# A change to a kernel

A Trainium2 kernel in raw Bass. Each change is traced through the code before it is run; then its result is given, and at the end why.

## The inputs

From the reference program:

~~~python
kernel_name = 'mk_flamingo_gated_d1_seqx_r4_3f2243'
~~~

The reference program's inputs, by name, type and shape:

~~~text
x: float32 [8, 112, 512]
ctx_2048: float32 [8, 375, 512]
g_xattn: float32 [1]
g_ffn: float32 [1]
L0_xattn_ln_w: float32 [512]
L0_xattn_ln_b: float32 [512]
L0_xattn_wq: float32 [2048, 512]
L0_xattn_wq_scale: float32 []
L0_xattn_q_in_scale: float32 [512]
L0_xattn_wqx: float32 [2048, 512]
L0_xattn_wqx_scale: float32 []
L0_xattn_qx_in_scale: float32 [512]
L0_xattn_wk: float32 [1024, 512]
L0_xattn_wk_scale: float32 []
L0_xattn_k_in_scale: float32 [512]
L0_xattn_wv: float32 [1024, 512]
L0_xattn_wv_scale: float32 []
L0_xattn_v_in_scale: float32 [512]
L0_xattn_w_kv_x: float32 [2048, 512]
L0_xattn_qln_w: float32 [128]
L0_xattn_qln_b: float32 [128]
L0_xattn_kln_w: float32 [128]
L0_xattn_kln_b: float32 [128]
L0_xattn_qxln_w: float32 [128]
L0_xattn_qxln_b: float32 [128]
L0_xattn_kxln_w: float32 [128]
L0_xattn_kxln_b: float32 [128]
L0_xattn_wproj: float32 [512, 4096]
L0_xattn_proj_w_scale: float32 []
L0_xattn_proj_in_scale: float32 []
L0_xattn_proj_smooth: float32 [4096]
L0_ffn_Wr: float32 [512, 8]
L0_ffn_Wg: float32 [8, 512, 512]
L0_ffn_Wu: float32 [8, 512, 512]
L0_ffn_Wd: float32 [8, 512, 512]
~~~

## The kernel

This version passes the check below. Parts that the changes do not touch are left out, as marked.

~~~python
from contextlib import ExitStack
import concourse.bass as bass
from concourse import mybir
F32 = mybir.dt.float32
F32R = mybir.dt.float32r
BF16 = mybir.dt.bfloat16
U16 = mybir.dt.uint16
U32 = mybir.dt.uint32
ALU = mybir.AluOpType
ACT = mybir.ActivationFunctionType
AX = mybir.AxisListType.X
P = 128
B, T, D = 8, 112, 512
TC, NC = 375, 3
CT = TC // NC
KB = D // P
NH, G, HD = 16, 8, 128
HPG = NH // G
GP = 4
HP = NH // GP
NT = B * T
EX, FF = 8, 512
FB = FF // P
# ... lines 24 to 29 stand in the diff
CQ, CQX, CK, CKX, CVX, CV = 0, 512, 1024, 1280, 1536, 1792
WC = 2048
LNC = 1536
V_LNW, V_LNB, V_SQ, V_SQX, V_SK, V_SV = 0, 4, 8, 12, 16, 20
V_QW, V_QB, V_KW, V_KB, V_QXW, V_QXB, V_KXW, V_KXB = range(24, 32)
NV = 32
S_WQ, S_WQX, S_WK, S_WV, S_PIN, S_PW, S_GX, S_GF = range(8)
# ... lines 37 to 42 stand in the diff
        def ps(ctx, name, shape, dt=F32):
            return ctx.enter_context(nc.psum_tensor(name, shape, dt))
        def sem(ctx, name):
            return ctx.enter_context(nc.semaphore(name))
        vec = sb(top, "vec", [P, NV])
        scal = sb(top, "scal", [P, 8])
        gate = sb(top, "gate", [P, 2])
        proj_scale = sb(top, "proj_scale", [P, 1])
# ... lines 51 to 56 stand in the diff
        with ExitStack() as c:
            xq = sb(c, "xq", [P, 4, KB, NT], BF16)
# ... lines 59 to 61 left out
            weights = CentredWeights(c, sb, sem, w_in, shared, wsc, wmul)
            with ExitStack() as c0:
                quantise_inputs(nc, c0, sb, ps, sem, x, vecs, scalars, smooth, vec, scal, gate,
# ... lines 65 to 82 stand in the diff
        self.raw = shared[:, :].rearrange("p (k n) -> p k n", k=KB)
        self.mean = sb(c, "w_mean", [P, KB, LNC // HD])
# ... lines 85 to 89 left out
    def fetch(self, sp, g, k):
        sp.dma_start(self.raw[:, k, :], self.w_in[g, :, k, :]).then_inc(self.in_done, 16)
    def means(self, v, g, k):
# ... lines 93 to 96 left out
        v.tensor_reduce(mean, self.raw[:, bass.ds(k, 1), 0:LNC].rearrange("p a (h d) -> p (a h) d", d=HD),
                        AX, ALU.add).then_inc(self.sum, 1)
        v.wait_ge(self.sum, 4 * g + k + 1)
        v.tensor_tensor(mean, mean, self.wmul[:, bass.ds(k, 1), :].rearrange("p a b -> p (a b)"),
                        ALU.mult).then_inc(self.mu, 1)
    def centre(self, act, g, k, part):
# ... lines 103 to 106 left out
        for h in range(4 * part, 4 * part + 4):
            cols = self.raw[:, block_k, h * HD:(h + 1) * HD].rearrange("p a b -> p (a b)")
# ... lines 109 to 112 left out
            else:
                act.activation(cols, cols, ACT.Identity, bias=mean)
        if part == 2:
            cols = self.raw[:, block_k, CV:WC].rearrange("p a b -> p (a b)")
            act.activation(cols, cols, ACT.Copy, scale=self.wsc[:, 3, block_k]).then_inc(self.cen, 1)
# ... lines 118 to 139 stand in the diff
    NORMS = []
    for j in range(TJ + LAG):
        if j < TJ:
            NORMS.append((0, j))
# ... lines 144 to 147 left out
    xs = sb(c, "xs", [P, TJ, D])
# ... lines 149 to 161 left out
    const_done = sem(c, "const_done")
    pool_self = sem(c, "pool_self")
# ... lines 164 to 174 left out
    y_done = sem(c, "y_done")
# ... lines 176 to 189 left out
    def _(pool):
# ... lines 191 to 194 left out
        pool.affine_select(out=ident[:, :], in_=ident[:, :], compare_op=ALU.not_equal, fill=1.0,
                           base=0, pattern=[[-1, P]], channel_multiplier=1).then_inc(const_done, 1)
# ... lines 197 to 203 left out
    def _(act):
# ... lines 205 to 219 left out
        for n in range(4):
            if n >= 2:
                act.wait_ge(round_done, n - 1)
            for k in range(KB):
                last = act.activation(yq[:, n % 2, k, :], hT[:, k, :], ACT.Copy, scale=inv[:, n, k:k + 1])
# ... lines 225 to 243 left out
    def _(v):
        count = [0]
        def link(ins):
            count[0] += 1
            ins.then_inc(dve, 1)
            v.wait_ge(dve, count[0])
# ... lines 250 to 267 left out
        for n in range(4):
            last = v.tensor_scalar(wsc[:, n, :], vec[:, V_SQ + 4 * n:V_SQ + 4 * n + 4],
                                   scal[:, S_WQ + n:S_WQ + n + 1], None, ALU.mult)
        link(last)
        for n, (lo, hi) in enumerate(((0, 4), (4, 8), (8, 10))):
            last = v.tensor_scalar(wmul[:, :, lo:hi], wsc[:, n, :].unsqueeze(2).to_broadcast([P, KB, hi - lo]),
                                   -1.0 / HD, None, ALU.mult)
        v.memset(wmul[:, :, 10:12], -1.0 / HD)
        for col in (V_KW, V_KB, V_KXW, V_KXB):
            last = v.tensor_scalar(vec[:, col:col + 1], vec[:, col:col + 1], SCALE, None, ALU.mult)
# ... lines 278 to 283 left out
        for n in range(4):
            v.wait_ge(y_done, n + 1)
            round_fp8(v, link, flat(xq[:, n, :, :]), flat(yq[:, n % 2, :, :]), flat(ye[:, :, :]),
                      flat(ysum[:, :, :])).then_inc(round_done, 1)
def flat(ap):
    return ap.rearrange("p a b -> p (a b)")
def round_fp8(v, link, out, y, e, total):
    link(v.tensor_scalar(y, y, FP8_MAX, -FP8_MAX, ALU.min, ALU.max))
    link(v.tensor_scalar(e.bitcast(U16), y.bitcast(U16), 0x7F80, None, ALU.bitwise_and))
    link(v.tensor_scalar(e, e, 2.0 ** -6, 1.5 * 2.0 ** 4, ALU.max, ALU.mult))
    link(v.tensor_tensor(total, y, e, ALU.add))
    return v.tensor_tensor(out, total, e, ALU.subtract)
# ... lines 296 to 302 stand in the diff
    smg = sb(c, "smg", [P, 8])
    c_raw = sb(c, "c_raw", [P, NC, KB, CT])
# ... lines 305 to 358 left out
    ex_done = sem(c, "ex_done")
# ... lines 360 to 386 left out
    def _(sp):
        def load_w(gp):
            for k in range(KB):
                sp.wait_ge(wl_done[k], gp + 1)
                sp.wait_ge(wh_done, 4 * gp + k + 1)
                weights.fetch(sp, gp, k)
# ... lines 393 to 396 left out
        def store(st):
            sp.wait_ge(ct_done, st + 1)
            sp.dma_start(catd[st], cat[:, :]).then_inc(cat_out, 16)
        sp.sem_inc(cat_out, 16)
        for gp in range(GP):
            s0 = gp * B
            for b in range(2):
                for k in range(NC):
# ... lines 405 to 410 stand in the diff
                for k in range(KB):
                    sp.wait_ge(wl_done[k], GP + 1)
                    sp.wait_ge(wh_done, 4 * GP + k + 1)
                for n in range(4):
                    sp.dma_start(shared[:, n * D:(n + 1) * D], wproj[0, n]).then_inc(wp_load[n], 16)
                sp.wait_ge(cat_out, 16 * (B + 1))
                sp.dma_start(cat_tile(shared), catd[0:B].rearrange("b p n -> p b n")
                             ).then_inc(cat_load[0], 16)
            with sp.Fori(2, B) as b:
                for k in range(NC):
                    load_c(s0 + b, b, k)
                store(s0 + b - 2)
        store(GP * B - 2)
        store(GP * B - 1)
# ... lines 425 to 430 stand in the diff
        pool.sem_inc(rs_done, 6)
        def rstd(s, j):
            rows, lo, hi = STAT[j]
            pool.wait_ge(rd_done, 6 * (s + 1) + j + 1)
            pool.tensor_tensor(va[0:rows, lo:hi], ss[0:rows, lo:hi], epst[0:rows, lo:hi],
                               ALU.add).then_inc(va_done, 1)
# ... lines 437 to 440 left out
        def c_low(s, k):
            pool.wait_ge(ch_done, 3 * (s + 1) + k + 1)
            pool.wait_ge(pj_rdy, 6 * s + 4 + k)
            pool.tensor_tensor(flat(c_lo[:, k, :, :]), flat(c_raw[:, k, :, :]),
                               flat(c_hi[:, k, :, :]).bitcast(F32), ALU.subtract).then_inc(cl_done, 1)
        def w_low(g, k):
            pool.wait_ge(wh_done, 4 * (g + 1) + k + 1)
            pool.tensor_tensor(w_lo[:, k, :], w_raw[:, k, :], w_hi[:, k, :].bitcast(F32),
                               ALU.subtract).then_inc(wl_done[k], 1)
# ... lines 450 to 463 left out
    def _(act):
# ... lines 465 to 478 left out
        def take(s, j, par):
            bank = p_proj[:, j % 2, :]
            act.wait_ge(pj_rdy, 6 * (s + 1) + j + 1)
            act.wait_ge(tr_rdy, 10 * s + (j + 1 if j < 3 else 5))
            if j < 2:
                act.activation((nq, nqx)[j][0:T, :], bank[0:T, :], ACT.Copy)
                n, rows = 512, T
            elif j == 2:
                act.wait_ge(ou_rdy, 2 * s)
                act.activation(nk[0:T, :], bank[0:T, 0:256], ACT.Copy)
                act.activation(val[0:T, par, :], bank[0:T, 256:512], ACT.Copy)
                n, rows = 256, T
            else:
                act.activation(nkx[0:CT, j - 3, :], bank[0:CT, 0:256], ACT.Copy)
                act.activation(valx[0:CT, par, j - 3, :], bank[0:CT, 256:512], ACT.Copy)
                n, rows = 256, CT
            act.wait_ge(rd_done, 6 * (s + 1) + j - 1)
            act.activation(sq[0:rows, j % 2, 0:n], bank[0:rows, 0:n], ACT.Square,
                           scale=float(HD) ** -0.5).then_inc(pj_done, 1)
        def turned(t, n):
# ... lines 499 to 503 left out
            dst = (qT[:, :], qxT[:, :], kT[:, :], kxT[:, 0, :], kxT[:, 1, :])[n]
# ... lines 505 to 507 left out
        def exp_self(t):
# ... lines 509 to 511 left out
            for h in range(HP):
                last = act.activation(pself[0:T, h, :], p_self[0:T, h * T:(h + 1) * T], ACT.Exp,
# ... lines 514 to 675 left out
    def _(v):
# ... lines 677 to 695 left out
        def inputs(s, b):
            v.wait_ge(pj_rdy, 6 * s + 3)
            for n in range(4):
                last = v.tensor_copy(xqs[:, n, :, :], xq[:, n, :, bass.ds(b * T, T)])
            last.then_inc(xqs_done, 1)
        def sums(s, j):
            rows, lo, hi = STAT[j]
# ... lines 703 to 707 left out
        def scale(s, j):
            rows, lo, hi = STAT[j]
# ... lines 710 to 825 left out
        with v.Fori(0, 3) as i:
            s = s0 + 2 * i
            step(s + 1, 2 * i + 2, s, None, False, None)
            step(s + 2, 2 * i + 3, s + 1, None, False, None)
        step(s0 + 7, None, s0 + 6, None, False, None)
# ... lines 831 to 838 stand in the diff
    w_lo = sb(c, "p_lo", [P, 2, D], F32R)
# ... lines 840 to 846 stand in the diff
    shift = sb(c, "shift", [P, TJ])
    acc = ps(c, "p_acc", [P, TJ, D])
# ... lines 849 to 854 left out
    x1_done = sem(c, "x1_done")
# ... lines 856 to 858 left out
    rstd_pow = sem(c, "rstd_pow")
    rstd_done = sem(c, "rstd_done1")
# ... lines 861 to 867 stand in the diff
    def _(sp):
        def load_cat(i, r):
            sp.dma_start(cat[r], catd[(2 * i + r) * B:(2 * i + r + 1) * B].rearrange("b p n -> p b n")
                         ).then_inc(cat_load[r], 16)
        def load_w(i, n):
            sp.wait_ge(hi_done, N * (i + 1) + n - 3)
            sp.wait_ge(lo_done, N * (i + 1) + n - 3)
            sp.dma_start(w_raw[:, n % 4, :], wproj[2 * i + n // NB, n % NB]).then_inc(w_load[n % 4], 16)
        load_cat(0, 1)
# ... lines 877 to 884 stand in the diff
                load_cat(1, n // NB)
            load_w(1, n)
            if n == NB:
                for m in range(3):
                    ffn.fetch(sp, W, 0, m)
    @block.gpsimd
    def _(pool):
        for j in range(TJ):
            one = slice(j, j + 1)
            pool.wait_ge(stat_done, j + 1)
            pool.tensor_tensor(rstd[:, one], mv[:, j, 1:2], mhalf[:, 0:1], ALU.pow).then_inc(rstd_pow, 1)
            pool.wait_ge(rstd_pow, j + 1)
            pool.tensor_tensor(shift[:, one], mv[:, j, 0:1], rstd[:, one], ALU.mult).then_inc(rstd_done, 1)
# ... lines 898 to 905 stand in the diff
                act.wait_ge(mm_done, N * (i + 1) + n - 1)
                act.activation(w_hi[:, n % 2, :], w_raw[:, n % 4, :], ACT.Copy).then_inc(hi_done, 1)
        ffn.high(act, 0, 0)
        ffn.high(act, 0, 1)
        for j in range(TJ):
            act.wait_ge(rstd_done, j + 1)
            act.activation(xs[:, j, :], x1[:, j, :], ACT.Identity, bias=shift[:, j:j + 1],
                           scale=rstd[:, j:j + 1]).then_inc(norm_done, 1)
        for n in range(2 * KB):
            k, (lo, hi) = n % KB, GROUP[n // KB]
# ... lines 916 to 922 stand in the diff
        def ready(i, n):
            pe.wait_ge(hi_done, N * (i + 1) + n + 1)
            pe.wait_ge(lo_done, N * (i + 1) + n + 1)
            pe.wait_ge(cr_done, N * (i + 1) + n + 1)
        def block_of(n, j, first=False, last=False):
# ... lines 928 to 939 left out
        for j in range(TJ):
            block_of(N - 2, j)
            block_of(N - 1, j, last=True).then_inc(acc_done, 1)
        pe.wait_ge(x1_done, 2)
        for n in range(2 * KB):
# ... lines 945 to 951 stand in the diff
            t.then_inc(tr_done, 1)
    @block.vector
# ... lines 954 to 961 stand in the diff
                v.wait_ge(cat_load[r], 16 * (i + 1))
# ... lines 963 to 966 left out
                v.tensor_tensor(w_lo[:, n % 2, :], w_raw[:, n % 4, :], w_hi[:, n % 2, :].bitcast(F32),
                                ALU.subtract).then_inc(lo_done, 1)
        ffn.low(v, 0, 0)
        ffn.low(v, 0, 1)
        v.wait_ge(x_in, 16)
        for j in range(TJ + 2):
# ... lines 973 to 979 stand in the diff
            if j >= 2:
                v.wait_ge(bn_done, j - 1)
                v.bn_aggr(mv[:, j - 2, :], st[:, j - 2, :]).then_inc(ag_done, 1)
# ... lines 983 to 1146 stand in the diff
            ins.then_inc(dve, 1)
            v.wait_ge(dve, count[0])
        def route():
            v.wait_ge(lg_rdy, 1)
            lp = p_lg[:, 0:TJ * EX].rearrange("p (b e) -> p b e", e=EX)
            link(v.tensor_reduce(m1[:, :], lp, AX, ALU.max))
            v.tensor_tensor(lg[:, :, :], lp, m1[:, :].unsqueeze(2).to_broadcast([P, TJ, EX]),
                            ALU.subtract).then_inc(lg_cen, 1)
            v.wait_ge(ex_done, 1)
            link(v.tensor_reduce(m1[:, :], pr[:, :, :], AX, ALU.add))
            link(v.reciprocal(m1[:, :], m1[:, :]))
            link(v.tensor_tensor(pr[:, :, :], pr[:, :, :], m1[:, :].unsqueeze(2).to_broadcast([P, TJ, EX]),
                                 ALU.mult))
            for j in range(TJ):
                last = v.max(top[:, j, :], pr[:, j, :])
            link(last)
            for j in range(TJ):
# ... lines 1164 to 1208 stand in the diff
    from concourse.bass_utils import run_bass_kernel_spmd
    a = {k: np.asarray(v) for k, v in inputs.items()}
    L = "L0_xattn_"
# ... lines 1212 to 1224 left out
    order = (1, 2, 0, 3)
    wproj = a[L + "wproj"].T.reshape(2, GP, 2, HPG, P, D).transpose(*order, 4, 5).reshape(GP, 8, P, D)
# ... lines 1227 to 1235 left out
    for name, v in arrays.items():
        v = np.ascontiguousarray(v)
        feed[f"in_{name}"] = v
        args.append(nc.dram_tensor(f"in_{name}", v.shape, mybir.dt.from_np(v.dtype), kind="ExternalInput").ap())
# ... lines 1240 to 1243 left out
~~~

## The check

Each version is built for the chip and then run in the instruction-level simulator with its race detector on. The run must end, and the outputs must be finite and agree with the reference within bounds. A version can fail by a data race, a semaphore race, a deadlock, NaN or inf, wrong values, a read of memory that it has not written, or a refusal by the build. The simulator fills memory that was never written with NaN and refuses most reads of bytes that still belong to an earlier tile.

## Change 1, to the kernel above

~~~diff
--- before.py
+++ after.py
@@ -24,6 +24,8 @@
 HALF = NT // 2
 TJ = NT // P
 GROUP = ((0, 4), (4, TJ))
+TI = 2 * TJ + EX - 1
+SLOTS = (EX + 1) * NT
 EPS = 1e-5
 SCALE = float(HD) ** -0.5
 FP8_MAX = 448.0
@@ -37,6 +39,7 @@
 def transformer_block(nc, x, ctxT, vecs, scalars, smooth, w_in, wproj, Wr, Wg, Wu, Wd, out):
     catd = nc.dram_tensor("cat_scratch", (GP * B, P, 8 * T), BF16)
     cat_w = catd.ap() if hasattr(catd, "ap") else catd
+    rows = nc.dram_tensor("expert_rows", (SLOTS, D), F32).ap()
     with ExitStack() as top:
         def sb(ctx, name, shape, dt=F32):
             return ctx.enter_context(nc.sbuf_tensor(name, shape, dt))
@@ -51,6 +54,9 @@
         ident = sb(top, "ident", [P, P])
         mhalf = sb(top, "mhalf", [P, 16])
         epst = sb(top, "epst", [P, 16])
+        zero = sb(top, "zero", [P, D])
+        zero_done = sem(top, "zero_done")
+        cleared = sem(top, "cleared")
         shared = sb(top, "shared", [P, KB * WC])
         wp_load = [sem(top, f"wp_load{r}") for r in range(4)]
         cat_load = [sem(top, f"cat_load{r}") for r in range(2)]
@@ -65,18 +71,18 @@
                                 proj_scale, ident, mhalf, epst, xq, smi, weights)
             with ExitStack() as c1:
                 attention(nc, c1, sb, ps, sem, ctxT, wproj, cat_w, vec, ident, mhalf, epst, xq, smi,
-                          weights, shared, wp_load, cat_load)
+                          weights, shared, wp_load, cat_load, rows, zero, zero_done, cleared)
         with ExitStack() as c:
             x1 = sb(c, "x1", [P, TJ, D])
-            xT = sb(c, "xT", [P, KB, NT])
-            xhi = sb(c, "xhi", [P, KB, NT], F32R)
-            xlo = sb(c, "xlo", [P, KB, NT], F32R)
+            wr = sb(c, "wr", [P, KB, EX])
+            wr_in = sem(c, "wr_in")
             ffn = SplitWeights(c, sb, sem)
             with ExitStack() as c2:
-                projection(nc, c2, sb, ps, sem, x, wproj, cat_w, (Wg, Wu, Wd), ident, mhalf,
-                           proj_scale, x1, xT, xhi, xlo, shared, wp_load, cat_load, ffn)
+                projection(nc, c2, sb, ps, sem, x, wproj, cat_w, (Wg, Wu, Wd), Wr, ident, mhalf,
+                           proj_scale, x1, wr, wr_in, shared, wp_load, cat_load, ffn)
             with ExitStack() as c3:
-                experts(nc, c3, sb, ps, sem, Wr, (Wg, Wu, Wd), gate, x1, xT, xhi, xlo, ffn, out)
+                experts(nc, c3, sb, ps, sem, (Wg, Wu, Wd), gate, ident, x1, wr, wr_in, shared, ffn,
+                        rows, cleared, out)
 class CentredWeights:
     def __init__(self, c, sb, sem, w_in, shared, wsc, wmul):
         self.w_in, self.wsc, self.wmul = w_in, wsc, wmul
@@ -118,22 +124,30 @@
 class SplitWeights:
     def __init__(self, c, sb, sem):
         self.raw = [sb(c, f"raw_{n}", [P, KB, FF]) for n in "gud"]
-        self.hi = [sb(c, f"hi_{n}", [P, KB, FF], F32R) for n in "gud"]
-        self.lo = [sb(c, f"lo_{n}", [P, KB, FF], F32R) for n in "gud"]
+        self.hi = [[sb(c, f"hi_{n}0", [P, KB, FF], F32R)] for n in "gud"]
+        self.lo = [[sb(c, f"lo_{n}0", [P, KB, FF], F32R)] for n in "gud"]
         self.load = [sem(c, f"load_{n}") for n in "gud"]
         self.h_done = [sem(c, f"hi_done_{n}") for n in "gud"]
         self.l_done = [sem(c, f"lo_done_{n}") for n in "gud"]
+    def second_slot(self, c, sb):
+        for n, name in enumerate("gud"):
+            self.hi[n].append(sb(c, f"hi_{name}1", [P, KB, FF], F32R))
+            self.lo[n].append(sb(c, f"lo_{name}1", [P, KB, FF], F32R))
     def fetch(self, sp, W, e, n):
-        sp.dma_start(self.raw[n][:, :, :], W[n][e].rearrange("(k p) f -> p k f", p=P)
-                     ).then_inc(self.load[n], 16)
-    def high(self, act, e, n):
-        act.wait_ge(self.load[n], 16 * (e + 1))
-        act.activation(flat(self.hi[n][:, :, :]), flat(self.raw[n][:, :, :]), ACT.Copy
+        which = W[n][e] if isinstance(e, int) else W[n][bass.ds(e, 1)].rearrange("a k f -> (a k) f")
+        sp.dma_start(self.raw[n][:, :, :], which.rearrange("(k p) f -> p k f", p=P)).then_inc(self.load[n], 16)
+    def high(self, act, i, n):
+        act.wait_ge(self.load[n], 16 * (i + 1))
+        act.activation(flat(self.hi[n][i % 2][:, :, :]), flat(self.raw[n][:, :, :]), ACT.Copy
                        ).then_inc(self.h_done[n], 1)
-    def low(self, v, e, n):
-        v.wait_ge(self.h_done[n], e + 2)
-        v.tensor_tensor(flat(self.lo[n][:, :, :]), flat(self.raw[n][:, :, :]),
-                        flat(self.hi[n][:, :, :]).bitcast(F32), ALU.subtract).then_inc(self.l_done[n], 1)
+    def low(self, eng, i, n):
+        eng.wait_ge(self.h_done[n], i + 1)
+        eng.tensor_tensor(flat(self.lo[n][i % 2][:, :, :]), flat(self.raw[n][:, :, :]),
+                          flat(self.hi[n][i % 2][:, :, :]).bitcast(F32), ALU.subtract).then_inc(self.l_done[n], 1)
+def normed_rows(shared):
+    return shared[:, KB * WC - TJ * D:].rearrange("p (j d) -> p j d", j=TJ)
+def normed_channels(shared):
+    return shared[:, 0:KB * NT].rearrange("p (k n) -> p k n", k=KB)
 def quantise_inputs(nc, c, sb, ps, sem, x, vecs, scalars, smooth, vec, scal, gate, proj_scale,
                     ident, mhalf, epst, xq, smi, weights):
     LAG = 3
@@ -296,7 +310,7 @@
 def cat_tile(shared):
     return shared[:, 4 * D:4 * D + B * 4 * T].bitcast(BF16).rearrange("p (b n) -> p b n", b=B)
 def attention(nc, c, sb, ps, sem, ctxT, wproj, catd, vec, ident, mhalf, epst, xq, smi,
-              weights, shared, wp_load, cat_load):
+              weights, shared, wp_load, cat_load, rows, zero, zero_done, cleared):
     w_raw, w_cen = weights.raw, weights.cen
     w_hi = sb(c, "w_hi", [P, KB, WC], F32R)
     w_lo = sb(c, "w_lo", [P, KB, WC], F32R)
@@ -405,6 +419,11 @@
                     load_c(s0 + b, b, k)
                 if gp > 0:
                     store(s0 + b - 2)
+            if gp == 0:
+                sp.wait_ge(zero_done, 1)
+                for e in range(EX + 1):
+                    sp.dma_start(rows[e * NT:(e + 1) * NT, :].rearrange("(j p) d -> p j d", p=P),
+                                 zero[:, :].unsqueeze(1).to_broadcast([P, TJ, D])).then_inc(cleared, 16)
             if gp + 1 < GP:
                 load_w(gp + 1)
             else:
@@ -425,6 +444,7 @@
         sp.wait_ge(cat_out, 16 * (GP * B + 1))
     @block.gpsimd
     def _(pool):
+        pool.memset(zero[:, :], 0.0).then_inc(zero_done, 1)
         pool.sem_inc(cl_done, 3)
         pool.sem_inc(wl_done[KB - 1], 1)
         pool.sem_inc(va_done, 6)
@@ -831,8 +851,8 @@
         step(None, None, s0 + 7, None, False, None)
 STAT = ((T, 0, 4), (T, 4, 8), (T, 8, 10), (CT, 10, 12), (CT, 12, 14), (CT, 14, 16))
 TURNED = (HP * T, HP * T, 2 * T, TC, TC)
-def projection(nc, c, sb, ps, sem, x, wproj, catd, W, ident, mhalf, proj_scale,
-               x1, xT, xhi, xlo, shared, w_load, cat_load, ffn):
+def projection(nc, c, sb, ps, sem, x, wproj, catd, W, Wr, ident, mhalf, proj_scale,
+               x1, wr, wr_in, shared, w_load, cat_load, ffn):
     NB = 8
     w_raw = shared[:, 0:4 * D].rearrange("p (r d) -> p r d", r=4)
     w_hi = sb(c, "p_hi", [P, 2, D], F32R)
@@ -840,7 +860,8 @@
     odd = sb(c, "p_cat", [P, B, NB * T], BF16)
     cat = (cat_tile(shared), odd[:, :, :])
     catr = sb(c, "p_catr", [P, 2, NT], F32R)
-    xs = sb(c, "xs1", [P, TJ, D])
+    xs = normed_rows(shared)
+    xT = normed_channels(shared)
     st = sb(c, "st1", [P, TJ, 6])
     mv = sb(c, "mv1", [P, TJ, 2])
     rstd = sb(c, "rstd1", [P, TJ])
@@ -861,7 +882,6 @@
     norm_done = sem(c, "norm_done1")
     tr_done = sem(c, "tr_done1")
     xT_done = sem(c, "xT_done")
-    xh_done = sem(c, "xh_done")
     block = c.enter_context(nc.Block())
     N = 2 * NB
     @block.sync
@@ -877,8 +897,9 @@
         for n in range(4, N):
             load_w(0, n)
             if n == 7:
-                sp.dma_start(xs[:, :, :], x.rearrange("b t d -> (b t) d").rearrange("(j p) d -> p j d", p=P)
+                sp.dma_start(x1[:, :, :], x.rearrange("b t d -> (b t) d").rearrange("(j p) d -> p j d", p=P)
                              ).then_inc(x_in, 16)
+                sp.dma_start(wr[:, :, :], Wr.rearrange("(k p) e -> p k e", p=P)).then_inc(wr_in, 16)
         for n in range(N):
             if n % NB == 0:
                 sp.wait_ge(cr_done, N + NB * (n // NB + 1))
@@ -898,8 +919,6 @@
     @block.scalar
     def _(act):
         act.sem_inc(hi_done, N)
-        for n in range(3):
-            act.sem_inc(ffn.h_done[n], 1)
         with act.Fori(0, GP // 2) as i:
             for n in range(N):
                 act.wait_ge(w_load[n % 4], 64 * i + 16 * (n // 4 + 1))
@@ -916,7 +935,6 @@
             cols = slice(lo * P, hi * P)
             act.wait_ge(tr_done, n + 1)
             act.activation(xT[:, k, cols], acc[:, n % 2, 0:(hi - lo) * P], ACT.Copy).then_inc(xT_done, 1)
-            act.activation(xhi[:, k, cols], acc[:, n % 2, 0:(hi - lo) * P], ACT.Copy).then_inc(xh_done, 1)
     @block.tensor
     def _(pe):
         pe.sem_inc(mm_done, N)
@@ -945,7 +963,7 @@
             k, (lo, hi) = n % KB, GROUP[n // KB]
             pe.wait_ge(norm_done, hi)
             if n >= 2:
-                pe.wait_ge(xh_done, n - 1)
+                pe.wait_ge(xT_done, n - 1)
             for j in range(lo, hi):
                 t = pe.transpose(acc[:, n % 2, (j - lo) * P:(j - lo + 1) * P], xs[:, j, k * P:(k + 1) * P],
                                  ident[:, :])
@@ -954,8 +972,6 @@
     def _(v):
         v.sem_inc(lo_done, N)
         v.sem_inc(cr_done, N)
-        for n in range(3):
-            v.sem_inc(ffn.l_done[n], 1)
         with v.Fori(0, GP // 2) as i:
             for n in range(N):
                 r, j = n // NB, n % NB
@@ -973,7 +989,7 @@
             if j < TJ:
                 v.wait_ge(acc_done, j + 1)
                 v.scalar_tensor_tensor(out=x1[:, j, :], in0=acc[:, j, :], scalar=proj_scale[:, 0:1],
-                                       in1=xs[:, j, :], op0=ALU.mult, op1=ALU.add).then_inc(x1_done, 1)
+                                       in1=x1[:, j, :], op0=ALU.mult, op1=ALU.add).then_inc(x1_done, 1)
             if 1 <= j <= TJ:
                 v.wait_ge(x1_done, j)
                 v.bn_stats(st[:, j - 1, :], x1[:, j - 1, :]).then_inc(bn_done, 1)
@@ -983,164 +999,280 @@
                 v.wait_ge(ag_done, j - 1)
                 v.tensor_scalar(mv[:, j - 2, 0:1], mv[:, j - 2, 0:1], -1.0, None, ALU.mult)
                 v.tensor_scalar(mv[:, j - 2, 1:2], mv[:, j - 2, 1:2], EPS, None, ALU.add).then_inc(stat_done, 1)
-        for n in range(2 * KB):
-            k, (lo, hi) = n % KB, GROUP[n // KB]
-            cols = slice(lo * P, hi * P)
-            v.wait_ge(xh_done, n + 1)
-            v.tensor_tensor(xlo[:, k, cols], xT[:, k, cols], xhi[:, k, cols].bitcast(F32), ALU.subtract)
-def experts(nc, c, sb, ps, sem, Wr, W, gate, x1, xT, xhi, xlo, ffn, out):
+def experts(nc, c, sb, ps, sem, W, gate, ident, x1, wr, wr_in, shared, ffn, rows, cleared, out):
+    ffn.second_slot(c, sb)
     hi, lo, h_done, l_done = ffn.hi, ffn.lo, ffn.h_done, ffn.l_done
-    sg = sb(c, "sg", [P, 2, HALF])
-    hf = sb(c, "hf", [P, 2, HALF])
-    hhi = sb(c, "hhi", [P, FB, NT], F32R)
-    hlo = sb(c, "hlo", [P, FB, NT], F32R)
-    ce = sb(c, "ce", [P, TJ])
-    coef = sb(c, "coef", [P, TJ, EX])
-    wr = sb(c, "wr", [P, KB, EX])
+    xs, xT = normed_rows(shared), normed_channels(shared)
+    back = shared[:, 0:2 * TJ * D].rearrange("p (n d) -> p n d", n=2 * TJ)
     lg = sb(c, "lg", [P, TJ, EX])
     pr = sb(c, "pr", [P, TJ, EX])
     m1 = sb(c, "m1", [P, TJ])
     top = sb(c, "top", [P, TJ, EX])
     idx = sb(c, "idx", [P, TJ, EX], U32)
     idf = sb(c, "idf", [P, TJ, EX])
-    iota = sb(c, "iota", [P, EX])
-    sel = sb(c, "sel", [P, TJ, EX])
-    pg = ps(c, "pg", [P, 2, 512])
-    pu = ps(c, "pu", [P, 2, 512])
-    pd = ps(c, "pd", [P, 2, 512])
+    one_hot = sb(c, "one_hot", [P, 2, TJ, EX])
+    chosen = sb(c, "chosen", [P, TJ, EX], BF16)
+    place = sb(c, "place", [P, TJ, EX])
+    picked = sb(c, "picked", [P, 2, TJ, EX])
+    slot_f = sb(c, "slot_f", [P, 2, TJ])
+    slot = sb(c, "slot", [P, 2, TJ], U32)
+    full = sb(c, "full", [P, EX, TJ])
+    n_tiles = sb(c, "n_tiles", [P, EX])
+    upto = sb(c, "upto", [P, EX, EX])
+    end = sb(c, "end", [P, EX])
+    past = sb(c, "past", [P, TI, EX])
+    before = sb(c, "before", [P, TI, EX])
+    of_tile = sb(c, "of_tile", [P, 2, TI])
+    tab = sb(c, "tab", [P, 2, TI], U32)
+    expert_no = sb(c, "expert_no", [P, EX])
+    expert_row = sb(c, "expert_row", [P, EX])
+    tile_no = sb(c, "tile_no", [P, TI])
+    tile_row = sb(c, "tile_row", [P, TI])
+    block_row = sb(c, "block_row", [P, TJ])
+    le = sb(c, "le", [P, EX, EX])
+    tri = sb(c, "tri", [P, P])
+    tri_bf = sb(c, "tri_bf", [P, P], BF16)
+    ones_bf = sb(c, "ones_bf", [P, P], BF16)
+    xr = sb(c, "xr", [P, 2, D])
+    xh = sb(c, "xh", [P, 2, KB, P], F32R)
+    xl = sb(c, "xl", [P, 2, KB, P], F32R)
+    sg = sb(c, "sg", [P, FF])
+    hf = sb(c, "hf", [P, FF])
+    hh = sb(c, "hh", [P, FB, P], F32R)
+    hl = sb(c, "hl", [P, FB, P], F32R)
+    y = sb(c, "y", [P, 2, D])
+    pg = ps(c, "pg", [P, 512])
+    pu = ps(c, "pu", [P, 512])
+    pd = ps(c, "pd", [P, 512])
+    p_x = ps(c, "p_x", [P, 512])
+    p_h = ps(c, "p_h", [P, 512])
     p_lg = ps(c, "p_lg", [P, 512])
-    gu_rdy = sem(c, "gu_rdy")
+    p_rank = ps(c, "p_rank", [P, 512])
+    p_count = ps(c, "p_count", [P, 512])
+    const_done = sem(c, "const_done2")
+    pool_self = sem(c, "pool_self2")
+    lg_rdy = sem(c, "lg_rdy")
+    lg_cen = sem(c, "lg_cen")
+    ex_done = sem(c, "lg_exp")
+    chosen_done = sem(c, "chosen_done")
+    rank_rdy = sem(c, "rank_rdy")
+    slot_done = sem(c, "slot_done")
+    tab_done = sem(c, "tab_done")
+    scattered = sem(c, "scattered")
+    dve = sem(c, "dve_chain2")
+    xr_in = [sem(c, f"xr_in{r}") for r in range(2)]
+    tx_rdy = sem(c, "tx_rdy")
+    xh_done = sem(c, "xh_done")
+    xl_done = sem(c, "xl_done")
+    g_rdy = sem(c, "g_rdy")
+    u_rdy = sem(c, "u_rdy")
     sg_done = sem(c, "sg_done")
-    hm_done = sem(c, "hm_done")
+    hf_done = sem(c, "hf_done")
+    th_rdy = sem(c, "th_rdy")
     hh_done = sem(c, "hh_done")
     hl_done = sem(c, "hl_done")
     dn_rdy = sem(c, "dn_rdy")
-    ac_done = sem(c, "ac_done")
-    ce_done = sem(c, "ce_done")
+    y_done = sem(c, "y_done2")
+    y_out = [sem(c, f"y_out{r}") for r in range(2)]
+    fetched = [sem(c, f"fetched{n}") for n in range(2 * TJ)]
+    x2_done = sem(c, "x2_done")
     stored = sem(c, "stored")
-    wr_in = sem(c, "wr_in")
-    iota_done = sem(c, "iota_done")
-    lg_rdy = sem(c, "lg_rdy")
-    lg_cen = sem(c, "lg_cen")
-    ex_done = sem(c, "lg_exp")
-    dve = sem(c, "dve_chain2")
     block = c.enter_context(nc.Block())
     tokens = out.rearrange("b t d -> (b t) d")
     @block.sync
     def _(sp):
-        sp.dma_start(wr[:, :, :], Wr.rearrange("(k p) e -> p k e", p=P)).then_inc(wr_in, 16)
-        with sp.Fori(1, EX) as e:
-            for n in range(3):
-                sp.wait_ge(h_done[n], e + 1)
-                sp.wait_ge(l_done[n], e + 1)
-                ffn.fetch(sp, W, e, n)
+        sp.wait_ge(tab_done, 1)
+        def expert_of(i):
+            return sp.value_load(tab[0:1, 1, i:i + 1], min_val=0, max_val=EX - 1)
+        def row_of(i):
+            return sp.value_load(tab[0:1, 0, i:i + 1], min_val=0, max_val=SLOTS - P)
+        def load_rows(i, row):
+            if i >= 2:
+                sp.wait_ge(tx_rdy, i - 1)
+            sp.dma_start(xr[:, i % 2, :], rows[bass.ds(row, P), :]).then_inc(xr_in[i % 2], 16)
+        def load_w(i, n, e):
+            sp.wait_ge(h_done[n], i)
+            sp.wait_ge(l_done[n], i)
+            ffn.fetch(sp, W, e, n)
+        def store(i, row):
+            sp.wait_ge(y_done, i + 1)
+            sp.dma_start(rows[bass.ds(row, P), :], y[:, i % 2, :]).then_inc(y_out[i % 2], 16)
+        e = expert_of(1)
+        load_w(1, 0, e)
+        load_w(1, 1, e)
+        at = {0: row_of(0), 1: row_of(1)}
+        sp.wait_ge(scattered, 16 * 2 * TJ)
+        load_rows(0, at[0])
+        load_rows(1, at[1])
+        for i in range(TI):
+            if i + 1 < TI:
+                load_w(i + 1, 2, e)
+            if i + 2 < TI:
+                e = expert_of(i + 2)
+                load_w(i + 2, 0, e)
+                at[i + 2] = row_of(i + 2)
+                load_rows(i + 2, at[i + 2])
+                load_w(i + 2, 1, e)
+            if i >= 1:
+                store(i - 1, at.pop(i - 1))
+        store(TI - 1, at.pop(TI - 1))
         for j in range(TJ):
-            sp.wait_ge(ac_done, TJ * EX + j + 1)
+            sp.wait_ge(x2_done, 2 * j + 2)
             sp.dma_start(tokens[j * P:(j + 1) * P, :], x1[:, j, :]).then_inc(stored, 16)
         sp.wait_ge(stored, 16 * TJ)
     @block.gpsimd
     def _(pool):
-        pool.iota(iota[:, :], pattern=[[1, EX]], base=0, channel_multiplier=0,
-                  allow_small_or_imprecise_dtypes=True).then_inc(iota_done, 1)
+        pool.iota(expert_no[:, :], pattern=[[1, EX]], base=0, channel_multiplier=0,
+                  allow_small_or_imprecise_dtypes=True).then_inc(pool_self, 1)
+        pool.iota(expert_row[:, :], pattern=[[NT, EX]], base=0, channel_multiplier=0,
+                  allow_small_or_imprecise_dtypes=True).then_inc(pool_self, 1)
+        pool.iota(tile_no[:, :], pattern=[[1, TI]], base=0, channel_multiplier=0,
+                  allow_small_or_imprecise_dtypes=True).then_inc(pool_self, 1)
+        pool.iota(tile_row[:, :], pattern=[[P, TI]], base=0, channel_multiplier=0,
+                  allow_small_or_imprecise_dtypes=True).then_inc(pool_self, 1)
+        pool.iota(block_row[:, :], pattern=[[P, TJ]], base=0, channel_multiplier=0,
+                  allow_small_or_imprecise_dtypes=True).then_inc(pool_self, 1)
+        pool.memset(le[:, :, :], 1.0).then_inc(pool_self, 1)
+        pool.memset(tri[:, :], 1.0).then_inc(pool_self, 1)
+        pool.memset(ones_bf[:, :], 1.0).then_inc(pool_self, 1)
+        pool.wait_ge(pool_self, 8)
+        pool.affine_select(out=le[:, :, :], in_=le[:, :, :], compare_op=ALU.is_ge, fill=0.0, base=0,
+                           pattern=[[1, EX], [-1, EX]], channel_multiplier=0).then_inc(pool_self, 1)
+        pool.affine_select(out=tri[:, :], in_=tri[:, :], compare_op=ALU.is_gt, fill=0.0, base=0,
+                           pattern=[[1, P]], channel_multiplier=-1).then_inc(pool_self, 1)
+        pool.wait_ge(pool_self, 10)
+        pool.tensor_copy(tri_bf[:, :], tri[:, :]).then_inc(const_done, 1)
+        pool.wait_ge(cleared, 16 * (EX + 1))
+        pool.wait_ge(slot_done, 1)
+        for j in range(TJ):
+            for r in range(2):
+                pool.indirect_dma_start(
+                    out=rows[:, :], out_offset=bass.IndirectOffsetOnAxis(ap=slot[:, r, j:j + 1], axis=0),
+                    in_=xs[:, j, :], in_offset=None).then_inc(scattered, 16)
+        for i in range(1, TI):
+            if i >= 2:
+                pool.wait_ge(u_rdy, i - 1)
+            ffn.low(pool, i, 1)
+        for r in range(2):
+            pool.wait_ge(y_out[r], 16 * ((TI + 1 - r) // 2))
+        for j in range(TJ):
+            for r in range(2):
+                pool.indirect_dma_start(
+                    out=back[:, 2 * j + r, :], out_offset=None, in_=rows[:, :],
+                    in_offset=bass.IndirectOffsetOnAxis(ap=slot[:, r, j:j + 1], axis=0)
+                ).then_inc(fetched[2 * j + r], 16)
     @block.scalar
     def _(act):
-        act.sem_inc(sg_done, 8)
-        act.sem_inc(hh_done, 8)
-        def split(e, n):
-            if n < 2:
-                act.wait_ge(gu_rdy, 8 * e + 8)
-            else:
-                act.wait_ge(dn_rdy, TJ * e + TJ)
-            ffn.high(act, e, n)
-        def silu(e, m):
-            act.wait_ge(gu_rdy, 8 * (e + 1) + m + 1)
-            act.wait_ge(hm_done, 8 * (e + 1) + m - 1)
-            act.activation(sg[:, m % 2, :], pg[:, m % 2, 0:HALF], ACT.Silu).then_inc(sg_done, 1)
-        def high(e, m):
-            act.wait_ge(hm_done, 8 * (e + 1) + m + 1)
-            act.wait_ge(dn_rdy, TJ * e + TJ)
-            act.activation(hhi[:, m % FB, m // FB * HALF:(m // FB + 1) * HALF], hf[:, m % 2, :],
-                           ACT.Copy).then_inc(hh_done, 1)
-        def expert(e, first=False, last=False):
-            silu(e, 0)
-            split(e, 2)
-            for m in range(1, 8):
-                high(e, m - 1)
-                silu(e, m)
-            high(e, 7)
-            if first:
-                act.wait_ge(lg_cen, 1)
-                act.activation(pr[:, :, :], lg[:, :, :], ACT.Exp).then_inc(ex_done, 1)
-            if not last:
-                split(e + 1, 0)
-                split(e + 1, 1)
-        expert(0, first=True)
-        with act.Fori(1, EX - 1) as e:
-            expert(e)
-        expert(EX - 1, last=True)
+        act.wait_ge(lg_cen, 1)
+        act.activation(pr[:, :, :], lg[:, :, :], ACT.Exp).then_inc(ex_done, 1)
+        def rows_high(i):
+            act.wait_ge(tx_rdy, i + 1)
+            if i >= 2:
+                act.wait_ge(u_rdy, i - 1)
+            act.activation(flat(xh[:, i % 2, :, :]), p_x[:, :], ACT.Copy).then_inc(xh_done, 1)
+        def inner_high(i):
+            act.wait_ge(th_rdy, i + 1)
+            if i >= 1:
+                act.wait_ge(dn_rdy, i)
+            act.activation(flat(hh[:, :, :]), p_h[:, :], ACT.Copy).then_inc(hh_done, 1)
+        def take(i):
+            act.wait_ge(dn_rdy, i + 1)
+            if i >= 2:
+                act.wait_ge(y_out[i % 2], 16 * (i // 2))
+            act.activation(y[:, i % 2, :], pd[:, :], ACT.Copy).then_inc(y_done, 1)
+        rows_high(0)
+        for i in range(TI):
+            if i >= 1:
+                inner_high(i - 1)
+            if i >= 2:
+                act.wait_ge(dn_rdy, i - 1)
+            ffn.high(act, i, 2)
+            act.wait_ge(g_rdy, i + 1)
+            if i >= 1:
+                act.wait_ge(hf_done, i)
+            act.activation(sg[:, :], pg[:, :], ACT.Silu).then_inc(sg_done, 1)
+            if i + 1 < TI:
+                if i >= 1:
+                    act.wait_ge(g_rdy, i)
+                ffn.high(act, i + 1, 0)
+                rows_high(i + 1)
+                if i >= 1:
+                    act.wait_ge(u_rdy, i)
+                ffn.high(act, i + 1, 1)
+            if i >= 1:
+                take(i - 1)
+        inner_high(TI - 1)
+        take(TI - 1)
     @block.tensor
     def _(pe):
-        pe.sem_inc(gu_rdy, 8)
-        pe.sem_inc(dn_rdy, TJ)
-        def expert(e, first=False):
-            for m in range(8):
-                f, h = m % FB, m // FB
-                if m == 0:
-                    for n in range(2):
-                        pe.wait_ge(h_done[n], e + 2)
-                        pe.wait_ge(l_done[n], e + 2)
-                pe.wait_ge(hm_done, 8 * (e + 1) + m - 1)
-                for n, bank in ((0, pg), (1, pu)):
-                    for i in range(3 * KB):
-                        k = i // 3
-                        w, a = ((hi, xhi), (hi, xlo), (lo, xhi))[i % 3]
-                        mm = pe.matmul(bank[:, m % 2, 0:HALF], w[n][:, k, f * P:(f + 1) * P],
-                                       a[:, k, h * HALF:(h + 1) * HALF], start=(i == 0), stop=(i == 3 * KB - 1))
-                mm.then_inc(gu_rdy, 1)
-            if first:
-                pe.wait_ge(wr_in, 16)
-                for j in range(TJ):
-                    for k in range(KB):
-                        mm = pe.matmul(p_lg[:, j * EX:(j + 1) * EX], xT[:, k, j * P:(j + 1) * P], wr[:, k, :],
-                                       start=(k == 0), stop=(k == KB - 1))
-                mm.then_inc(lg_rdy, 1)
-            pe.wait_ge(h_done[2], e + 2)
-            pe.wait_ge(l_done[2], e + 2)
-            for j in range(TJ):
-                if j == 0:
-                    pe.wait_ge(hl_done, 8 * (e + 1) + FB)
-                elif (j + 1) * P > HALF >= j * P:
-                    pe.wait_ge(hl_done, 8 * (e + 1) + 2 * FB)
-                pe.wait_ge(ac_done, TJ * (e + 1) + j - 1)
-                for i in range(3 * FB):
-                    k = i // 3
-                    a, w = ((hhi, hi), (hhi, lo), (hlo, hi))[i % 3]
-                    mm = pe.matmul(pd[:, j % 2, :], a[:, k, j * P:(j + 1) * P], w[2][:, k, :],
-                                   start=(i == 0), stop=(i == 3 * FB - 1))
-                mm.then_inc(dn_rdy, 1)
-        expert(0, first=True)
-        with pe.Fori(1, EX) as e:
-            expert(e)
+        pe.wait_ge(wr_in, 16)
+        for j in range(TJ):
+            for k in range(KB):
+                mm = pe.matmul(p_lg[:, j * EX:(j + 1) * EX], xT[:, k, j * P:(j + 1) * P], wr[:, k, :],
+                               start=(k == 0), stop=(k == KB - 1))
+        mm.then_inc(lg_rdy, 1)
+        pe.wait_ge(const_done, 1)
+        pe.wait_ge(chosen_done, 1)
+        for j in range(TJ):
+            pe.matmul(p_count[:, 0:EX], ones_bf[:, :], chosen[:, j, :], start=(j == 0), stop=(j == TJ - 1))
+        ranks = p_rank[:, 0:TJ * EX].rearrange("p (j e) -> p j e", e=EX)
+        pe.matmul(p_rank[:, 0:TJ * EX], tri_bf[:, :], flat(chosen[:, :, :]), start=True, stop=False,
+                  skip_group_check=True)
+        for j in range(TJ - 1):
+            mm = pe.matmul(ranks[:, j + 1:TJ, :], ones_bf[:, :],
+                           chosen[:, j, :].unsqueeze(1).to_broadcast([P, TJ - 1 - j, EX]),
+                           start=False, stop=(j == TJ - 2), skip_group_check=True)
+        mm.then_inc(rank_rdy, 1)
+        def turn_rows(i):
+            pe.wait_ge(xr_in[i % 2], 16 * (i // 2 + 1))
+            if i >= 1:
+                pe.wait_ge(xl_done, i)
+            for k in range(KB):
+                mm = pe.transpose(p_x[:, k * P:(k + 1) * P], xr[:, i % 2, k * P:(k + 1) * P], ident[:, :])
+            mm.then_inc(tx_rdy, 1)
+        def up(i, n):
+            bank, done = ((pg, g_rdy), (pu, u_rdy))[n]
+            pe.wait_ge(h_done[n], i + 1)
+            pe.wait_ge(l_done[n], i + 1)
+            if i >= 1:
+                pe.wait_ge((sg_done, hf_done)[n], i)
+            for m in range(3 * KB):
+                k = m // 3
+                a, w = ((xh, hi), (xh, lo), (xl, hi))[m % 3]
+                mm = pe.matmul(bank[:, :], a[:, i % 2, k, :], w[n][i % 2][:, k, :],
+                               start=(m == 0), stop=(m == 3 * KB - 1))
+            mm.then_inc(done, 1)
+        def down(i):
+            pe.wait_ge(h_done[2], i + 1)
+            pe.wait_ge(l_done[2], i + 1)
+            pe.wait_ge(hl_done, i + 1)
+            if i >= 1:
+                pe.wait_ge(y_done, i)
+            for m in range(3 * FB):
+                k = m // 3
+                a, w = ((hh, hi), (hh, lo), (hl, hi))[m % 3]
+                mm = pe.matmul(pd[:, :], a[:, k, :], w[2][i % 2][:, k, :],
+                               start=(m == 0), stop=(m == 3 * FB - 1))
+            mm.then_inc(dn_rdy, 1)
+        turn_rows(0)
+        for i in range(TI):
+            pe.wait_ge(xh_done, i + 1)
+            pe.wait_ge(xl_done, i + 1)
+            up(i, 0)
+            up(i, 1)
+            if i + 1 < TI:
+                turn_rows(i + 1)
+            if i >= 1:
+                down(i - 1)
+            pe.wait_ge(hf_done, i + 1)
+            if i >= 1:
+                pe.wait_ge(hl_done, i)
+            for k in range(FB):
+                mm = pe.transpose(p_h[:, k * P:(k + 1) * P], hf[:, k * P:(k + 1) * P], ident[:, :])
+            mm.then_inc(th_rdy, 1)
+        down(TI - 1)
     @block.vector
     def _(v):
-        v.sem_inc(hm_done, 8)
-        v.sem_inc(hl_done, 8)
-        v.sem_inc(ac_done, TJ)
-        def product(e, m):
-            v.wait_ge(sg_done, 8 * (e + 1) + m + 1)
-            v.wait_ge(hh_done, 8 * (e + 1) + m - 1)
-            v.tensor_tensor(hf[:, m % 2, :], sg[:, m % 2, :], pu[:, m % 2, 0:HALF], ALU.mult).then_inc(hm_done, 1)
-        def low(e, m):
-            v.wait_ge(hh_done, 8 * (e + 1) + m + 1)
-            cols = slice(m // FB * HALF, (m // FB + 1) * HALF)
-            v.tensor_tensor(hlo[:, m % FB, cols], hf[:, m % 2, :], hhi[:, m % FB, cols].bitcast(F32),
-                            ALU.subtract).then_inc(hl_done, 1)
-        def add(e, j):
-            v.wait_ge(dn_rdy, TJ * (e + 1) + j + 1)
-            if j == 0:
-                v.wait_ge(ce_done, e + 1)
-            v.scalar_tensor_tensor(out=x1[:, j, :], in0=pd[:, j % 2, :], scalar=ce[:, j:j + 1],
-                                   in1=x1[:, j, :], op0=ALU.mult, op1=ALU.add).then_inc(ac_done, 1)
         count = [0]
         def link(ins):
             count[0] += 1
@@ -1164,45 +1296,94 @@
                 last = v.max_index(idx[:, j, :], top[:, j, :], pr[:, j, :])
             link(last)
             link(v.tensor_copy(idf[:, :, :], idx[:, :, :]))
+            v.wait_ge(const_done, 1)
+            no = expert_no[:, :].unsqueeze(1).to_broadcast([P, TJ, EX])
+            for r in range(2):
+                last = v.tensor_tensor(one_hot[:, r, :, :], no,
+                                       idf[:, :, r].unsqueeze(2).to_broadcast([P, TJ, EX]), ALU.is_equal)
+            link(last)
+            v.tensor_tensor(chosen[:, :, :], one_hot[:, 0, :, :], one_hot[:, 1, :, :],
+                            ALU.add).then_inc(chosen_done, 1)
+        def tiles():
+            v.wait_ge(rank_rdy, 1)
+            link(v.tensor_tensor(full[:, :, :], p_count[:, 0:EX].unsqueeze(2).to_broadcast([P, EX, TJ]),
+                                 block_row[:, :].unsqueeze(1).to_broadcast([P, EX, TJ]), ALU.is_gt))
+            link(v.tensor_reduce(n_tiles[:, :], full[:, :, :], AX, ALU.add))
+            link(v.tensor_scalar(n_tiles[:, 0:1], n_tiles[:, 0:1], 1.0, None, ALU.max))
+            link(v.tensor_tensor(upto[:, :, :], n_tiles[:, :].unsqueeze(1).to_broadcast([P, EX, EX]),
+                                 le[:, :, :], ALU.mult))
+            link(v.tensor_reduce(end[:, :], upto[:, :, :], AX, ALU.add))
+            link(v.tensor_tensor(past[:, :, :], end[:, :].unsqueeze(1).to_broadcast([P, TI, EX]),
+                                 tile_no[:, :].unsqueeze(2).to_broadcast([P, TI, EX]), ALU.is_le))
+            v.tensor_reduce(of_tile[:, 1, :], past[:, :, :], AX, ALU.add)
+            link(v.tensor_tensor(before[:, :, :], past[:, :, :],
+                                 n_tiles[:, :].unsqueeze(1).to_broadcast([P, TI, EX]), ALU.mult))
+            link(v.tensor_reduce(of_tile[:, 0, :], before[:, :, :], AX, ALU.add))
+            link(v.scalar_tensor_tensor(out=of_tile[:, 0, :], in0=of_tile[:, 0, :], scalar=-float(P),
+                                        in1=tile_row[:, :], op0=ALU.mult, op1=ALU.add))
+            link(v.scalar_tensor_tensor(out=of_tile[:, 0, :], in0=of_tile[:, 1, :], scalar=float(NT),
+                                        in1=of_tile[:, 0, :], op0=ALU.mult, op1=ALU.add))
+            link(v.tensor_scalar(of_tile[:, 1, :], of_tile[:, 1, :], EX - 1.0, None, ALU.min))
+            v.tensor_copy(tab[:, :, :], of_tile[:, :, :]).then_inc(tab_done, 1)
+        def slots():
+            link(v.tensor_tensor(place[:, :, :], p_rank[:, 0:TJ * EX].rearrange("p (b e) -> p b e", e=EX),
+                                 expert_row[:, :].unsqueeze(1).to_broadcast([P, TJ, EX]), ALU.add))
+            for r in range(2):
+                last = v.tensor_tensor(picked[:, r, :, :], one_hot[:, r, :, :], place[:, :, :], ALU.mult)
+            link(last)
+            link(v.tensor_reduce(slot_f[:, :, :], picked[:, :, :, :], AX, ALU.add))
+            v.tensor_copy(slot[:, :, :], slot_f[:, :, :]).then_inc(slot_done, 1)
+        def gates():
             link(v.tensor_tensor(m1[:, :], top[:, :, 0], top[:, :, 1], ALU.add))
             link(v.reciprocal(m1[:, :], m1[:, :]))
             link(v.tensor_scalar(m1[:, :], m1[:, :], gate[:, 1:2], None, ALU.mult))
             link(v.tensor_tensor(top[:, :, :], top[:, :, :], m1[:, :].unsqueeze(2).to_broadcast([P, TJ, EX]),
                                  ALU.mult))
-            v.wait_ge(iota_done, 1)
-            io = iota[:, :].unsqueeze(1).to_broadcast([P, TJ, EX])
-            for r, dst in ((0, coef), (1, sel)):
-                link(v.tensor_tensor(dst[:, :, :], io, idf[:, :, r].unsqueeze(2).to_broadcast([P, TJ, EX]),
-                                     ALU.is_equal))
-                link(v.tensor_tensor(dst[:, :, :], dst[:, :, :],
-                                     top[:, :, r].unsqueeze(2).to_broadcast([P, TJ, EX]), ALU.mult))
-            link(v.tensor_tensor(coef[:, :, :], coef[:, :, :], sel[:, :, :], ALU.add))
-        def expert(e, first=False, last=False):
-            product(e, 0)
-            ffn.low(v, e, 2)
-            for m in range(1, 8):
-                low(e, m - 1)
-                product(e, m)
-            low(e, 7)
-            if first:
-                route()
-            v.wait_ge(ac_done, TJ * e + TJ)
-            v.tensor_copy(ce[:, :], coef[:, :, bass.ds(e, 1)].rearrange("p j e -> p (j e)")
-                          ).then_inc(ce_done, 1)
-            add(e, 0)
-            add(e, 1)
-            if not last:
-                ffn.low(v, e + 1, 0)
-            add(e, 2)
-            add(e, 3)
-            if not last:
-                ffn.low(v, e + 1, 1)
-            for j in range(4, TJ):
-                add(e, j)
-        expert(0, first=True)
-        with v.Fori(1, EX - 1) as e:
-            expert(e)
-        expert(EX - 1, last=True)
+        def rows_low(i):
+            v.wait_ge(xh_done, i + 1)
+            if i >= 2:
+                v.wait_ge(u_rdy, i - 1)
+            v.tensor_tensor(flat(xl[:, i % 2, :, :]), p_x[:, :], flat(xh[:, i % 2, :, :]).bitcast(F32),
+                            ALU.subtract).then_inc(xl_done, 1)
+        def inner_low(i):
+            v.wait_ge(hh_done, i + 1)
+            if i >= 1:
+                v.wait_ge(dn_rdy, i)
+            v.tensor_tensor(flat(hl[:, :, :]), p_h[:, :], flat(hh[:, :, :]).bitcast(F32),
+                            ALU.subtract).then_inc(hl_done, 1)
+        def product(i):
+            v.wait_ge(sg_done, i + 1)
+            v.wait_ge(u_rdy, i + 1)
+            if i >= 1:
+                v.wait_ge(th_rdy, i)
+            v.tensor_tensor(hf[:, :], sg[:, :], pu[:, :], ALU.mult).then_inc(hf_done, 1)
+        route()
+        tiles()
+        slots()
+        rows_low(0)
+        for i in range(TI):
+            if i >= 1:
+                inner_low(i - 1)
+            if i >= 2:
+                v.wait_ge(dn_rdy, i - 1)
+            ffn.low(v, i, 2)
+            if i + 1 < TI:
+                if i >= 1:
+                    v.wait_ge(g_rdy, i)
+                ffn.low(v, i + 1, 0)
+            product(i)
+            if i == 0:
+                gates()
+            if i + 1 < TI:
+                rows_low(i + 1)
+        inner_low(TI - 1)
+        for j in range(TJ):
+            for r in range(2):
+                v.wait_ge(fetched[2 * j + r], 16)
+                if r == 1:
+                    v.wait_ge(x2_done, 2 * j + 1)
+                v.scalar_tensor_tensor(out=x1[:, j, :], in0=back[:, 2 * j + r, :], scalar=top[:, j, r:r + 1],
+                                       in1=x1[:, j, :], op0=ALU.mult, op1=ALU.add).then_inc(x2_done, 1)
 def kernel(**inputs):
     import numpy as np
     import concourse.bacc as bacc
~~~

### Trace

1. Hunks in order.
 - Constants: TJ = 7, so TI = 21 and SLOTS = 9·896 = 8064.
 - DRAM `expert_rows` [8064, 512]; top-level `zero` (2 KiB), `zero_done`, `cleared`.
 - xT/xhi/xlo leave the outer scope; `wr`, `wr_in` enter it.
 - SplitWeights gets two slots for hi and lo, counters now start at 0, and fetch takes a register expert.
 - `normed_rows` and `normed_channels` are views of `shared`.
 - Attention: memset of `zero`, nine clearing DMAs.
 - Projection: x is loaded into x1, Wr is loaded, xs and xT live in `shared`, and the xh/xlo work is removed.
 - Experts is rewritten: rank, scatter, 21 tiles, gather; eight PSUM banks.

2. Clearing. Each DMA `rows[e * NT:(e + 1) * NT, :]` covers 896 rows, and e = 0..8 covers all 8064. Could `zero` be reused while these are in flight? It is top-level. `pool.wait_ge(cleared, 16 * (EX + 1))` asks for 144 = 9·16 before any scatter.

3. Projection aliasing. xs is columns 4608..8191, xT is 0..3583, w_raw is 0..2047 and cat_tile is 2048..5631. Could xs overwrite cat_tile while it is being read? The xs write follows rstd_done, stat_done, acc_done, and so the matmuls of n = 15 whose `ready` waits hi_done, lo_done and cr_done. All reads of w_raw and cat precede that, and xT comes later still. xs and xT are disjoint.

4. x1 is now both load target and `in1`. `v.wait_ge(x_in, 16)` precedes the first use. Transposes reuse a bank after `pe.wait_ge(xT_done, n - 1)`; the removed xhi copy and xlo subtraction were the other users of those values. That closes.

5. Space in experts, per partition.
 - Top: shared 32768, zero 2048, ident 512, others about 300, giving about 35.6 KB.
 - x1 14336, wr 128, weights 73728, second slots 49152.
 - xr, xh, xl, y: 16384. sg, hf, hh, hl: 8192. Small tiles about 6.3 KB.
 - The sum is about 203,800 bytes, against about 212,990 usable by the Trainium skill's SBUF page; over 8 KiB is left.
 - PSUM is eight tiles of 2 KiB, exactly eight banks, with projection's `p_acc` released.
 - Attention grows by 2 KiB; its total cannot be formed from the printed lines.

6. Ranks. tri keeps col − p > 0, so lhsT gives the sum over p' < p. Then `ones_bf` adds block j to blocks j+1..6 with start=False. Does that add or overwrite? The first matmul, start=True, wrote all 56 columns, so their bits are set and later ones add, as the Trainium skill's PSUM page states. Values are small integers in fp32; 0 and 1 are exact in bf16. p_count is another bank and precedes rank_rdy's matmul in PE order.

7. Tile table. n_tiles = ceil(count/128), since count > 128k is summed over k = 0..6; expert 0 has at least 1. The total of counts is 1792 = 14·128. The most tiles: eight experts, 14+7 = 21; with expert 0 empty, 1 + 14 + 6 = 21. TI covers it. Tile 0 is always expert 0, matching the fetch made in projection. Past the end: row 7168 + (i − n)·128; worst i = 20, n = 14 gives 7936 = SLOTS − P, the stated max_val. NT·of_tile[1] is used before the clamp to 7. The unlinked write of of_tile[:, 1] is followed by three linked ops on Vector's FIFO before its read.

8. Constants. Pool waits pool_self 8 before the in-place selects and 10 before the tri_bf copy, whose const_done covers all tables for PE and Vector.

9. Deadlock, first trips.
 - SP: load_w(1,0) and (1,1) need h_done, l_done ≥ 1, made in projection. It then waits scattered 224 = 14·16; scatters need slot_done and cleared only.
 - i=0: load_w(1,2) needs high(0,2) and low(0,2). load_w(2,0) needs high(1,0), after Silu(0), and Vector's low(1,0). Product(0) sits behind low(1,0), but Silu(0) and high(1,0) do not wait on product(0). load_w(2,1) needs rows_high(1), which needs turn_rows(1); xr 1 is already loaded. Pool's low(1,1) follows high(1,1).
 - i=1: load_w(2,2) needs inner_high(0), so hf_done 1 and th_rdy 1, both reachable. Act's take(0) needs down(0), which needs hl_done 1, first on Vector's trip. store(0) needs y_done 1. No cycle.

10. Middle and last. At i=3, take(2) needs y_out[0] ≥ 16, from store(0) issued at SP's i=1. At i=20, take(19) needs y_out[1] ≥ 144: stores 1,3,..,17 are nine, and 17 went out at i=18. take(20) needs 160: stores 0..18 are ten, the last at i=19. Pool's end waits are 16·11 and 16·10; there are eleven even and ten odd stores.

11. Slot reuse. high(i+1,0) waits g_rdy ≥ i, freeing slot (i−1)%2; high(i+1,1) and Pool's low wait u_rdy likewise; slot 2 waits dn_rdy ≥ i−1. xh/xl wait u_rdy ≥ i−1, hh/hl dn_rdy ≥ i, hf th_rdy ≥ i, sg hf_done ≥ i. raw is refetched after both h_done and l_done.

12. PSUM conflicts. p_x is read by Act, then by Vector behind xh_done; PE rewrites after xl_done ≥ i. p_h has the same shape via hh_done and hl_done. pg, pu and pd have one reader each, with sg_done, hf_done and y_done before the next write.

13. Shared DMA semaphores. Can two in-flight loads mix on xr_in[r]? load_rows(i) waits tx_rdy ≥ i−1, so load i−2 was consumed. Stores on y_out[r] are separated by take's wait. load[n] is separated by h_done. `scattered` and `cleared` are waited only at their totals.

14. DRAM. Is store(0) ordered with load_rows(3)? No wait orders them, but tiles own distinct 128-row ranges, so concrete addresses do not meet. Scatter slots expert·896 + rank are unique. The printed lines do not show whether the detector takes such dynamic accesses as the whole tensor; that is the residual risk.

15. Tail. `back` covers columns 0..7167, over xT and xs. xs was read by the scatters; y_out follows store, which SP issues after scattered 224. xT reads precede lg_rdy. Each gather has its own `fetched`, and the second add waits x2_done ≥ 2j+1. `top` is scaled in gates(), linked, before the adds. Padding rows are zero, so no NaN comes from them.

16. New operands: GpSimd touches no PSUM (`low` uses raw, hi, lo). Each Vector op has at most one PSUM input. Whether omitted attention lines rebind `rows` is not shown.

17. No fault was found. The riskiest access is the gather into `back` over xs, closed by `pool.wait_ge(y_out[r], ...)` behind `sp.wait_ge(scattered, 16 * 2 * TJ)`. The forecast is a pass, with some doubt over the dynamic DRAM accesses.

Verdict before the run: it passes the check (chance of passing: 80 in 100).

### Result

The version passed the check. It also gave the right result on a Trainium2 chip.

## Why change 1 passed

A near version failed with a data race:

~~~text
RaceCondition: Single-core race (core 0)
WRITE(rows_out) without proper synchronization with prior op WRITE(rows_out) that updates y_out0 to 144, but this WRITE only waited on y_out0 >= 128. Both are SDMA packets (numbered per (queue, engine) ring, over the whole run, in the order their producers registered them): prior is packets on HWDGE queue of SP (qSPDynamicHW) engines 0,1,2,3,4,5,6,7,8,9,10,11,12,13,14,15 (#296 on engine 0); current is packets on HWDGE queue of SP (qSPDynamicHW) engines 0,1,2,3,4,5,6,7,8,9,10,11,12,13,14,15 (#301 on engine 0): same ring (engine 0), but no packet from #296 up to (not including) #301 carries DMB  [cut]
[cut]
~~~

From that version to this one (the hunks that bear on the fault; 7 others are left out):

~~~diff
--- before.py
+++ after.py
@@ -26,5 +26,5 @@
 GROUP = ((0, 4), (4, TJ))
 TI = 2 * TJ + EX - 1
-SLOTS = EX * NT + P
+SLOTS = (EX + 1) * NT
 EPS = 1e-5
 SCALE = float(HD) ** -0.5
@@ -40,6 +40,5 @@
     catd = nc.dram_tensor("cat_scratch", (GP * B, P, 8 * T), BF16)
     cat_w = catd.ap() if hasattr(catd, "ap") else catd
-    rows_in = nc.dram_tensor("rows_in", (SLOTS, D), F32).ap()
-    rows_out = nc.dram_tensor("rows_out", (SLOTS, D), F32).ap()
+    rows = nc.dram_tensor("expert_rows", (SLOTS, D), F32).ap()
     with ExitStack() as top:
         def sb(ctx, name, shape, dt=F32):
@@ -423,8 +422,7 @@
             if gp == 0:
                 sp.wait_ge(zero_done, 1)
-                for e in range(EX):
-                    sp.dma_start(rows_in[e * NT:(e + 1) * NT, :].rearrange("(j p) d -> p j d", p=P),
+                for e in range(EX + 1):
+                    sp.dma_start(rows[e * NT:(e + 1) * NT, :].rearrange("(j p) d -> p j d", p=P),
                                  zero[:, :].unsqueeze(1).to_broadcast([P, TJ, D])).then_inc(cleared, 16)
-                sp.dma_start(rows_in[EX * NT:SLOTS, :], zero[:, :]).then_inc(cleared, 16)
             if gp + 1 < GP:
                 load_w(gp + 1)
@@ -1088,9 +1086,9 @@
             return sp.value_load(tab[0:1, 1, i:i + 1], min_val=0, max_val=EX - 1)
         def row_of(i):
-            return sp.value_load(tab[0:1, 0, i:i + 1], min_val=0, max_val=EX * NT)
+            return sp.value_load(tab[0:1, 0, i:i + 1], min_val=0, max_val=SLOTS - P)
         def load_rows(i, row):
             if i >= 2:
                 sp.wait_ge(tx_rdy, i - 1)
-            sp.dma_start(xr[:, i % 2, :], rows_in[bass.ds(row, P), :]).then_inc(xr_in[i % 2], 16)
+            sp.dma_start(xr[:, i % 2, :], rows[bass.ds(row, P), :]).then_inc(xr_in[i % 2], 16)
         def load_w(i, n, e):
             sp.wait_ge(h_done[n], i)
@@ -1099,12 +1097,12 @@
         def store(i, row):
             sp.wait_ge(y_done, i + 1)
-            sp.dma_start(rows_out[bass.ds(row, P), :], y[:, i % 2, :]).then_inc(y_out[i % 2], 16)
+            sp.dma_start(rows[bass.ds(row, P), :], y[:, i % 2, :]).then_inc(y_out[i % 2], 16)
         e = expert_of(1)
         load_w(1, 0, e)
         load_w(1, 1, e)
-        rows = {0: row_of(0), 1: row_of(1)}
+        at = {0: row_of(0), 1: row_of(1)}
         sp.wait_ge(scattered, 16 * 2 * TJ)
-        load_rows(0, rows[0])
-        load_rows(1, rows[1])
+        load_rows(0, at[0])
+        load_rows(1, at[1])
         for i in range(TI):
             if i + 1 < TI:
@@ -1326,6 +1324,5 @@
             link(v.scalar_tensor_tensor(out=of_tile[:, 0, :], in0=of_tile[:, 1, :], scalar=float(NT),
                                         in1=of_tile[:, 0, :], op0=ALU.mult, op1=ALU.add))
-            v.tensor_scalar(of_tile[:, 1, :], of_tile[:, 1, :], EX - 1.0, None, ALU.min)
-            link(v.tensor_scalar(of_tile[:, 0, :], of_tile[:, 0, :], float(EX * NT), None, ALU.min))
+            link(v.tensor_scalar(of_tile[:, 1, :], of_tile[:, 1, :], EX - 1.0, None, ALU.min))
             v.tensor_copy(tab[:, :, :], of_tile[:, :, :]).then_inc(tab_done, 1)
         def slots():
~~~

The pass rests on every one of the 21 tiles owning its own 128 rows of `rows`, since nothing orders one tile's store with the next tile's. Tiles past the last used one are where this could most easily break. There `of_tile[:, 1, :]` is still 8 when multiplied by `NT`, and the min to `EX - 1.0` comes afterwards, so the row is 7168 + 128·(i − n), n being the number of used tiles. Each idle tile gets a fresh block. With n at least 14 and i at most 20 the highest row is 7936, which is `SLOTS - P`, and the clear covers `EX + 1` blocks of 896.

The near version clamped the row to `float(EX * NT)`, so every idle tile stored to rows 7168 to 7295 of `rows_out`. Its message shows two writes of `rows_out` from SP's queue: the prior raises y_out0 to 144, the ninth even store, store(16). The current one had only y_out0 >= 128 behind it, the value `take(16)` waits for, so it is likely store(17). That the same ring does not order them is said by the message and by the Trainium skill's DMA page. Both stores likely carry zeros to rows that no gather reads, so harm on a chip is doubtful there (not run).

The trace in hindsight. The forecast was right. Step 7 decided it, with the row formula for idle tiles and its bound of 7936; step 14 then used it for distinct 128-row ranges. The recount agrees: 203,804 bytes against about 208 KiB, a count of 14·16 = 224 for the scatters and 9·16 = 144 for the clears, eleven even and ten odd stores.

Step 14 tested a store against a later tile's load, while the near version's fault is store against store; its distinct ranges cover both. Its doubt about the detector is settled for this run: no false overlap was reported. Step 5 for attention's total, step 3 for the cat reads and step 16 for `rows` rested on left-out lines; the pass settles them for the simulator.

To carry over. When a change gives a fixed number of tiles computed DRAM rows, work out the row of each unused tile too: a clamp that sends several to one block makes their stores race unless a completion wait separates them, even on one queue.
